# A change to a kernel

A Trainium2 kernel in Tile. Each change is traced through the code before it is run; then its result is given, and at the end why.

## The inputs

The reference program's inputs, by name, type and shape:

~~~text
L0_attn_x: float32 [8, 256, 128]
L0_attn_W_q: float32 [128, 128]
L0_attn_W_k: float32 [128, 128]
L0_attn_W_v: float32 [128, 128]
L0_ffn_Wr1: float32 [128, 64]
L0_ffn_br1: float32 [64]
L0_ffn_ln_scale: float32 [64]
L0_ffn_ln_bias: float32 [64]
L0_ffn_Wr2: float32 [64, 8]
L0_ffn_br2: float32 [8]
L0_ffn_W1: float32 [8, 128, 1024]
L0_ffn_b1: float32 [8, 1024]
L0_ffn_W2: float32 [8, 512, 128]
L0_ffn_b2: float32 [8, 128]
L1_attn_conv1_w: float32 [512, 1, 5]
L1_attn_conv1_b: float32 [512]
L1_attn_conv2_w: float32 [128, 4, 5]
L1_attn_conv2_b: float32 [128]
L1_attn_ln0_g: float32 [128]
L1_attn_ln0_b: float32 [128]
L1_attn_Wq: float32 [4, 128, 128]
L1_attn_bq: float32 [4, 128]
L1_attn_Wk: float32 [4, 128, 128]
L1_attn_bk: float32 [4, 128]
L1_attn_Wv: float32 [4, 128, 128]
L1_attn_bv: float32 [4, 128]
L1_attn_lnA_g: float32 [4, 128]
L1_attn_lnA_b: float32 [4, 128]
L1_attn_W1: float32 [128, 512]
L1_attn_b1: float32 [512]
L1_attn_W2: float32 [512, 128]
L1_attn_b2: float32 [128]
L1_attn_ln2_g: float32 [128]
L1_attn_ln2_b: float32 [128]
L1_ffn_w1_w: float32 [512, 128]
L1_ffn_w1_s: float32 [512]
L1_ffn_w2_w: float32 [512, 128]
L1_ffn_w2_s: float32 [512]
L1_ffn_h1_w: float32 [512, 512]
L1_ffn_h1_s: float32 [512]
L1_ffn_h2_w: float32 [512, 512]
L1_ffn_h2_s: float32 [512]
L1_ffn_w3_w: float32 [128, 512]
L1_ffn_w3_s: float32 [128]
~~~

## The kernel

This version passes the check below.

~~~python
from contextlib import ExitStack
import numpy as np
import concourse.bass as bass
import concourse.tile as tile
from concourse import mybir
from concourse._compat import with_exitstack
from concourse.masks import make_identity
F32 = mybir.dt.float32
I32 = mybir.dt.int32
AF = mybir.ActivationFunctionType
ALU = mybir.AluOpType
AX = mybir.AxisListType
PSUM = bass.MemoryType.PSUM
P = 128
B, N, D = 8, 256, 128
T = B * N
NB = 4
TB = T // NB
NT = TB // P
BB = TB // N
E, F = 8, 512
FC = F // P
R = 64
L, NH = 4, 16
HD = D // NH
J, KW = 4, 5
PADN = N + KW - 1
_COLS = [
    ("b1", E * 2 * FC), ("b2", E), ("conv1_w", J * KW), ("conv1_b", J), ("conv2_w", J * KW), ("conv2_b", 1),
    ("bq", L), ("fb1", FC), ("fb2", 1), ("w1_s", FC), ("w2_s", FC), ("h1_s", FC), ("h2_s", FC), ("w3_s", 1),
]
_ROWS = [
    ("br1", R), ("br2", E), ("ln0_g", D), ("ln0_b", D), ("lnA_g", L * D), ("lnA_b", L * D),
    ("bkv", L * 2 * D), ("ln2_g", D), ("ln2_b", D),
]
_TABS = [
    ("cosT", N), ("sinT", N), ("cos", N // P * D), ("ssin", N // P * D), ("rot", D), ("heads", D), ("head", NH), ("rev", E),
]
def _offsets(spec):
    at, found = 0, {}
    for name, n in spec:
        found[name] = (at, at + n)
        at += n
    return found, at
COLS, N_COLS = _offsets(_COLS)
ROWS, N_ROWS = _offsets(_ROWS)
TABS, N_TABS = _offsets(_TABS)
def _tables():
    inv = np.float32(1.0) / np.float32(10000.0) ** (np.arange(0, D, 2, dtype=np.float32) / np.float32(D))
    freqs = np.repeat(np.arange(N, dtype=np.float32)[:, None] * inv[None, :], 2, axis=-1).astype(np.float32)
    cos, sin = np.cos(freqs), np.sin(freqs)
    ssin = sin * np.where(np.arange(D) % 2 == 0, -1.0, 1.0).astype(np.float32)
    rot = np.zeros((D, D), np.float32)
    even = np.arange(0, D, 2)
    rot[even + 1, even] = -1.0
    rot[even, even + 1] = 1.0
    head = (np.arange(D)[:, None] // HD == np.arange(NH)[None, :]).astype(np.float32)
    heads = np.repeat(head, HD, axis=1) / np.float32(N)
    def by_token(a):
        return a.reshape(N // P, P, D).transpose(1, 0, 2).reshape(P, -1)
    parts = {
        "cosT": cos.T, "sinT": sin.T, "cos": by_token(cos), "ssin": by_token(ssin), "rot": rot, "heads": heads,
        "head": head, "rev": np.tile(np.arange(E, 0, -1, dtype=np.float32), (P, 1)),
    }
    tabs = np.concatenate([parts[n] for n, _ in _TABS], axis=1).astype(np.float32)
    sel = np.zeros((E, E, P), np.float32)
    sel[np.arange(E), np.arange(E), :] = 1.0
    return np.ascontiguousarray(tabs), sel
@with_exitstack
def tile_network(ctx: ExitStack, tc: tile.TileContext, a: dict, out: bass.AP):
    nc = tc.nc
    const = ctx.enter_context(tc.tile_pool(name="const", bufs=1))
    stream = ctx.enter_context(tc.tile_pool(name="stream", bufs=12))
    feat = ctx.enter_context(tc.tile_pool(name="feat", bufs=8))
    hidp = ctx.enter_context(tc.tile_pool(name="hid", bufs=3))
    tmpp = ctx.enter_context(tc.tile_pool(name="tmp", bufs=10))
    expp = ctx.enter_context(tc.tile_pool(name="experts", bufs=3))
    small = ctx.enter_context(tc.tile_pool(name="small", bufs=4))
    psp = ctx.enter_context(tc.tile_pool(name="ps", bufs=8, space=PSUM))
    def res():
        return stream.tile([P, NT, D], F32, tag="res", name="res")
    def featT():
        return feat.tile([P, TB], F32, tag="featT", name="featT")
    def hidden():
        return hidp.tile([P, J * BB * PADN], F32, tag="hid", name="hid")
    def tmp():
        return tmpp.tile([P, TB], F32, tag="tmp", name="tmp")
    def ps():
        return psp.tile([P, TB], F32, tag="ps", name="ps")
    def by_tile(ap, n=NT):
        return ap.rearrange("p (i d) -> p i d", i=n)
    def load(shape, src, tag, eng=None):
        t = const.tile(shape, F32, tag=tag, name=tag)
        (eng or nc.sync).dma_start(out=t, in_=src)
        return t
    ident = const.tile([P, P], F32, tag="ident", name="ident")
    make_identity(nc, ident)
    xs = []
    for blk in range(NB):
        x = res()
        nc.sync.dma_start(
            out=x, in_=a["x"][blk * TB : (blk + 1) * TB, :].rearrange("(i p) d -> p i d", p=P)
        )
        xs.append(x)
    wqkv = load([P, 3 * D], a["wqkv"], "wqkv", nc.gpsimd)
    wr1 = load([P, R], a["Wr1"], "wr1", nc.gpsimd)
    wr2 = load([R, E], a["Wr2"], "wr2", nc.gpsimd)
    lnr = load([R, 2], a["lnr"], "lnr", nc.gpsimd)
    cols = load([P, N_COLS], a["cols"], "cols", nc.gpsimd)
    rows = load([P, N_ROWS], a["rows"].partition_broadcast(P), "rows", nc.gpsimd)
    sel = load([E, E, P], a["sel"], "sel", nc.gpsimd)
    tabs = load([P, N_TABS], a["tabs"], "tabs", nc.gpsimd)
    experts = {}
    def load_expert(e):
        w1 = expp.tile([P, 2 * F], F32, tag="w1", name="w1")
        w2 = expp.tile([P, FC, D], F32, tag="w2", name="w2")
        nc.sync.dma_start(out=w1, in_=a["W1"][e])
        nc.sync.dma_start(out=w2, in_=a["W2"][e].rearrange("(c p) d -> p c d", p=P))
        experts[e] = (w1, w2)
    for e in range(2):
        load_expert(e)
    wq = load([P, L, D], a["Wq"].rearrange("l d c -> d l c"), "wq", nc.gpsimd)
    wkv = const.tile([P, L, 2, D], F32, tag="wkv", name="wkv")
    nc.gpsimd.dma_start(out=wkv[:, :, 0, :], in_=a["Wk"].rearrange("l d c -> d l c"))
    nc.gpsimd.dma_start(out=wkv[:, :, 1, :], in_=a["Wv"].rearrange("l d c -> d l c"))
    fw1 = load([P, F], a["fW1"], "fw1", nc.gpsimd)
    fw2 = load([P, FC, D], a["fW2"].rearrange("(c p) d -> p c d", p=P), "fw2", nc.gpsimd)
    g1 = load([P, F], a["w1T"], "g1", nc.gpsimd)
    g2 = load([P, F], a["w2T"], "g2", nc.gpsimd)
    gh1 = load([P, FC, F], a["h1T"].rearrange("(c p) o -> p c o", p=P), "gh1", nc.gpsimd)
    gh2 = load([P, FC, F], a["h2T"].rearrange("(c p) o -> p c o", p=P), "gh2", nc.gpsimd)
    g3 = load([P, FC, D], a["w3T"].rearrange("(c p) o -> p c o", p=P), "g3", nc.gpsimd)
    ones = const.tile([P, P], F32, tag="ones", name="ones")
    nc.gpsimd.memset(ones, 1.0 / N)
    def col(name, i=0):
        at = COLS[name][0] + i
        return cols[:, at : at + 1]
    def row(name, i=0, n=None):
        at, end = ROWS[name]
        n = n or end - at
        return rows[:, at + i * n : at + (i + 1) * n]
    def tab(name):
        return tabs[:, TABS[name][0] : TABS[name][1]]
    diag = const.tile([P, J * KW, P], F32, tag="diag", name="diag")
    for i in range(J * KW):
        nc.gpsimd.tensor_scalar_mul(diag[:, i, :], ident, col("conv1_w", i))
    def rsqrt(src, n, op, scalar):
        v = small.tile([P, n], F32, tag=f"rs_v{n}", name="rs_v")
        nc.vector.tensor_scalar(v, src, scalar, None, op)
        half = small.tile([P, n], I32, tag=f"rs_i{n}", name="rs_i")
        nc.vector.tensor_single_scalar(half, v.bitcast(I32), 1, ALU.logical_shift_right)
        y = small.tile([P, n], F32, tag=f"rs_y{n}", name="rs_y")
        nc.vector.tensor_scalar(y.bitcast(I32), half, -1.0, float(0x5F3759DF), ALU.mult, ALU.add)
        nc.vector.tensor_scalar(v, v, -0.5, None, ALU.mult)
        t = small.tile([P, n], F32, tag=f"rs_t{n}", name="rs_t")
        for _ in range(3):
            nc.vector.tensor_mul(t, y, v)
            nc.vector.tensor_mul(t, t, y)
            nc.vector.scalar_tensor_tensor(y, t, 1.5, y, ALU.add, ALU.mult)
        return y
    def layernorm(dst, src, eps, g=None, b=None):
        width = src.shape[-1]
        stats = small.tile([P, NT, 6], F32, tag="stats", name="stats")
        mv = small.tile([P, NT, 2], F32, tag="mv", name="mv")
        for i in range(NT):
            nc.vector.bn_stats(stats[:, i, :], src[:, i, :])
            nc.vector.bn_aggr(mv[:, i, :], stats[:, i, :])
        rstd = rsqrt(mv[:, :, 1], NT, ALU.add, eps)
        for i in range(NT):
            nc.vector.tensor_scalar(
                dst[:, i, :], src[:, i, :], mv[:, i, 0:1], rstd[:, i : i + 1], ALU.subtract, ALU.mult
            )
        if g is not None:
            shape = [P, NT, width]
            nc.vector.tensor_mul(dst, dst, g.unsqueeze(1).to_broadcast(shape))
            nc.gpsimd.tensor_add(dst, dst, b.unsqueeze(1).to_broadcast(shape))
    def transposed(src):
        p = ps()
        for i in range(NT):
            nc.tensor.transpose(p[:, i * P : (i + 1) * P], src[:, i, :], ident)
        return p
    def to_feat(src):
        p = transposed(src)
        t = featT()
        nc.scalar.copy(t, p)
        return t
    def to_tokens(srcT):
        p = ps()
        for i in range(NT):
            nc.tensor.transpose(p[:, i * P : (i + 1) * P], srcT[:, i * P : (i + 1) * P], ident)
        return by_tile(p)
    def dense(w, src, n_in=1):
        p = ps()
        for c in range(n_in):
            nc.tensor.matmul(p, lhsT=w(c), rhs=src(c), start=(c == 0), stop=(c == n_in - 1))
        return p
    def attention0(x):
        xT = to_feat(x)
        qkv = hidden()[:, : NT * 3 * D].rearrange("p (i s d) -> p i s d", i=NT, s=3)
        sums = small.tile([P, NT, 2], F32, tag="sums", name="sums")
        for i in range(NT):
            p = ps()
            nc.tensor.matmul(p[:, : 3 * D], lhsT=xT[:, i * P : (i + 1) * P], rhs=wqkv, start=True, stop=True)
            nc.scalar.copy(qkv[:, i].rearrange("p s d -> p (s d)"), p[:, : 3 * D])
        sq = hidden()[:, : NT * 2 * D].rearrange("p (i s d) -> p i s d", i=NT, s=2)
        for i in range(NT):
            nc.vector.tensor_mul(sq[:, i], qkv[:, i, 0:2, :], qkv[:, i, 0:2, :])
        nc.vector.tensor_reduce(sums, sq, AX.X, ALU.add)
        rn = rsqrt(sums.rearrange("p i s -> p (i s)"), 2 * NT, ALU.max, 1e-24)
        kv = by_tile(tmp())
        for i in range(NT):
            nc.vector.scalar_tensor_tensor(
                kv[:, i, :], qkv[:, i, 1, :], rn[:, 2 * i + 1 : 2 * i + 2], qkv[:, i, 2, :], ALU.mult, ALU.mult
            )
        feats = ps()
        tiles = NT // BB
        for b in range(BB):
            for i in range(tiles):
                nc.tensor.matmul(
                    feats[:, b * D : (b + 1) * D], lhsT=ones, rhs=kv[:, b * tiles + i, :],
                    start=(i == 0), stop=(i == tiles - 1),
                )
        s = by_tile(tmp())
        for i in range(NT):
            b = i // tiles
            nc.vector.scalar_tensor_tensor(
                s[:, i, :], qkv[:, i, 0, :], rn[:, 2 * i : 2 * i + 1], feats[:, b * D : (b + 1) * D], ALU.mult, ALU.mult
            )
        nc.vector.tensor_add(s, s, x)
        y = res()
        layernorm(y, s, 1e-5)
        return y
    xs = [attention0(x) for x in xs]
    logits = const.tile([P, NB * NT, E], F32, tag="logits", name="logits")
    xTs = [to_feat(x) for x in xs]
    def router(blk):
        p = ps()[:, : NT * R].rearrange("p (i r) -> p i r", i=NT)
        for i in range(NT):
            nc.tensor.matmul(p[:, i, :], lhsT=xTs[blk][:, i * P : (i + 1) * P], rhs=wr1, start=True, stop=True)
        h = tmp()[:, : NT * R].rearrange("p (i r) -> p i r", i=NT)
        nc.vector.tensor_add(h, p, row("br1").unsqueeze(1).to_broadcast([P, NT, R]))
        hn = tmp()[:, : NT * R].rearrange("p (i r) -> p i r", i=NT)
        layernorm(hn, h, 1e-6)
        pT = ps()
        for i in range(NT):
            nc.tensor.transpose(pT[:R, i * P : (i + 1) * P], hn[:, i, :], ident)
        hT = tmp()
        nc.scalar.activation(hT[:R, :], pT[:R, :], AF.Gelu_apprx_tanh, bias=lnr[:, 1:2], scale=lnr[:, 0:1])
        pl = ps()[:, : NT * E].rearrange("p (i e) -> p i e", i=NT)
        for i in range(NT):
            nc.tensor.matmul(pl[:, i, :], lhsT=hT[:R, i * P : (i + 1) * P], rhs=wr2, start=True, stop=True)
        nc.vector.tensor_add(
            logits[:, blk * NT : (blk + 1) * NT, :], pl, row("br2").unsqueeze(1).to_broadcast([P, NT, E])
        )
    for blk in range(NB):
        router(blk)
    NTT = NB * NT
    wide = [P, NTT, E]
    def every(name):
        return const.tile(wide, F32, tag=name, name=name)
    def each(name):
        return const.tile([P, NTT], F32, tag=name, name=name)
    def spread(v):
        return v.unsqueeze(2).to_broadcast(wide)
    probs, key, top1, top2, rest = every("probs"), every("key"), every("top1"), every("top2"), every("rest")
    m0, m1, m2, km, den = each("m0"), each("m1"), each("m2"), each("km"), each("den")
    rev = tab("rev").unsqueeze(1).to_broadcast(wide)
    nc.vector.tensor_reduce(m0, logits, AX.X, ALU.max)
    nc.vector.tensor_sub(probs, logits, spread(m0))
    nc.scalar.activation(probs, probs, AF.Exp)
    nc.vector.tensor_reduce(den, probs, AX.X, ALU.add)
    nc.vector.reciprocal(den, den)
    nc.vector.tensor_mul(probs, probs, spread(den))
    def top(dst, best, src):
        nc.vector.tensor_reduce(best, src, AX.X, ALU.max)
        nc.vector.tensor_tensor(key, src, spread(best), ALU.is_equal)
        nc.vector.tensor_mul(key, key, rev)
        nc.vector.tensor_reduce(km, key, AX.X, ALU.max)
        nc.vector.tensor_tensor(dst, key, spread(km), ALU.is_equal)
    top(top1, m1, probs)
    nc.vector.scalar_tensor_tensor(rest, top1, -2.0, probs, ALU.mult, ALU.add)
    top(top2, m2, rest)
    nc.vector.tensor_add(den, m1, m2)
    nc.vector.reciprocal(den, den)
    nc.vector.tensor_mul(m1, m1, den)
    nc.vector.tensor_mul(m2, m2, den)
    nc.vector.tensor_mul(top1, top1, spread(m1))
    nc.vector.tensor_mul(top2, top2, spread(m2))
    nc.vector.tensor_add(top1, top1, top2)
    maskT = const.tile([E, NB, TB], F32, tag="maskT", name="maskT")
    for blk in range(NB):
        p = ps()
        for i in range(NT):
            nc.tensor.transpose(p[:E, i * P : (i + 1) * P], top1[:, blk * NT + i, :], ident)
        nc.vector.tensor_copy(maskT[:, blk, :], p[:E, :])
    accs = [const.tile([P, TB], F32, tag=f"acc{blk}", name=f"acc{blk}") for blk in range(NB)]
    def expert_in(e, blk):
        w1, _ = experts[e]
        g = hidden()[:, : FC * TB].rearrange("p (c t) -> p c t", c=FC)
        for c in range(FC):
            p2 = dense(lambda _: w1[:, F + c * P : F + (c + 1) * P], lambda _: xTs[blk])
            p1 = dense(lambda _: w1[:, c * P : (c + 1) * P], lambda _: xTs[blk])
            gl = tmp()
            nc.scalar.activation(gl, p2, AF.Gelu_apprx_tanh, bias=col("b1", e * 2 * FC + FC + c))
            nc.vector.scalar_tensor_tensor(g[:, c, :], p1, col("b1", e * 2 * FC + c), gl, ALU.add, ALU.mult)
        return g
    def expert_out(e, blk, g):
        _, w2 = experts[e]
        mp = dense(lambda _: sel[:, e, :], lambda _: maskT[:, blk, :])
        m = tmp()
        nc.scalar.copy(m, mp)
        y = dense(lambda c: w2[:, c, :], lambda c: g[:, c, :], FC)
        if e == 0:
            nc.vector.scalar_tensor_tensor(accs[blk], y, col("b2", e), m, ALU.add, ALU.mult)
        else:
            ym = tmp()
            nc.vector.scalar_tensor_tensor(ym, y, col("b2", e), m, ALU.add, ALU.mult)
            nc.vector.tensor_add(accs[blk], accs[blk], ym)
    pending = None
    for e in range(E):
        if e + 2 < E:
            load_expert(e + 2)
        for blk in range(NB):
            g = expert_in(e, blk)
            if pending is not None:
                expert_out(*pending)
            pending = (e, blk, g)
    expert_out(*pending)
    def finish_experts(blk):
        s = by_tile(tmp())
        nc.vector.tensor_add(s, to_tokens(accs[blk]), xs[blk])
        y = res()
        layernorm(y, s, 1e-5)
        return y
    xs = [finish_experts(blk) for blk in range(NB)]
    def conv(x):
        xp = tmpp.tile([P, BB, PADN], F32, tag="xp", name="xp", bufs=2)
        h1 = hidden().rearrange("p (j b n) -> p j b n", j=J, b=BB)
        for t in (xp, h1):
            nc.gpsimd.memset(t[..., 0:2], 0.0)
            nc.gpsimd.memset(t[..., N + 2 : N + 4], 0.0)
        nc.scalar.copy(xp[:, :, 2 : N + 2], transposed(x).rearrange("p (b n) -> p b n", b=BB))
        for j in range(J):
            p = ps()
            for k in range(KW):
                nc.tensor.matmul(
                    p, lhsT=diag[:, j * KW + k, :], rhs=xp[:, :, k : k + N], start=(k == 0), stop=(k == KW - 1)
                )
            nc.scalar.activation(
                h1[:, j, :, 2 : N + 2], p.rearrange("p (b n) -> p b n", b=BB), AF.Gelu, bias=col("conv1_b", j)
            )
        acc = tmp()
        ab = acc.rearrange("p (b n) -> p b n", b=BB)
        for j in range(J):
            for k in range(KW):
                src, w = h1[:, j, :, k : k + N], col("conv2_w", j * KW + k)
                if j == k == 0:
                    nc.vector.tensor_scalar(ab, src, w, col("conv2_b"), ALU.mult, ALU.add)
                else:
                    nc.vector.scalar_tensor_tensor(ab, src, w, ab, ALU.mult, ALU.add)
        s = by_tile(tmp())
        nc.vector.tensor_add(s, to_tokens(acc), x)
        h = res()
        layernorm(h, s, 1e-12, row("ln0_g"), row("ln0_b"))
        return h
    hs = [conv(x) for x in xs]
    tiles = NT // BB
    per_batch = [P, BB, N]
    def linear_attention(l, h):
        hT = to_feat(h)
        q = tmp()
        nc.scalar.activation(q, dense(lambda _: wq[:, l, :], lambda _: hT), AF.Gelu, bias=col("bq", l))
        nc.gpsimd.tensor_scalar_add(q, q, 0.21)
        qr = tmp()
        qs = tmp()
        cosT = tab("cosT").unsqueeze(1).to_broadcast(per_batch)
        sinT = tab("sinT").unsqueeze(1).to_broadcast(per_batch)
        nc.gpsimd.tensor_mul(qr.rearrange("p (b n) -> p b n", b=BB), q.rearrange("p (b n) -> p b n", b=BB), cosT)
        nc.vector.tensor_mul(
            qs.rearrange("p (b n) -> p b n", b=BB),
            dense(lambda _: tab("rot"), lambda _: q).rearrange("p (b n) -> p b n", b=BB),
            sinT,
        )
        nc.vector.tensor_add(qr, qr, qs)
        kv = hidden()[:, : NT * 2 * D].rearrange("p (i s d) -> p i s d", i=NT, s=2)
        bkv = row("bkv", l, 2 * D).unsqueeze(1).to_broadcast([P, 2, 2 * D])
        for i in range(0, NT, 2):
            p = ps()
            for n in range(2):
                nc.tensor.matmul(
                    p[:, n * 2 * D : (n + 1) * 2 * D], lhsT=hT[:, (i + n) * P : (i + n + 1) * P],
                    rhs=wkv[:, l].rearrange("p s d -> p (s d)"), start=True, stop=True,
                )
            nc.vector.tensor_add(
                kv[:, i : i + 2].rearrange("p i s d -> p i (s d)"), p.rearrange("p (i c) -> p i c", i=2), bkv
            )
        k = tmp()
        nc.scalar.activation(by_tile(k), kv[:, :, 0, :], AF.Gelu)
        kr, ks = tmp(), tmp()
        kb = k.rearrange("p (b n) -> p b n", b=BB)
        cos = tab("cos").unsqueeze(1).to_broadcast(per_batch)
        nc.vector.scalar_tensor_tensor(kr.rearrange("p (b n) -> p b n", b=BB), kb, 0.21, cos, ALU.add, ALU.mult)
        pairs = k.rearrange("p (b n two) -> p b n two", b=BB, two=2)
        outs = ks.rearrange("p (b n two) -> p b n two", b=BB, two=2)
        ssin = tab("ssin").rearrange("p (n two) -> p n two", two=2)
        for side in range(2):
            nc.vector.scalar_tensor_tensor(
                outs[:, :, :, side], pairs[:, :, :, 1 - side], 0.21,
                ssin[:, :, side].unsqueeze(1).to_broadcast([P, BB, N // 2]), ALU.add, ALU.mult,
            )
        nc.gpsimd.tensor_add(kr, kr, ks)
        pm, pkv = ps(), ps()
        for b in range(BB):
            for i in range(tiles):
                t = b * tiles + i
                nc.tensor.matmul(
                    pm[:, b : b + 1], lhsT=k[:, t * P : (t + 1) * P], rhs=ones[:, 0:1],
                    start=(i == 0), stop=(i == tiles - 1),
                )
        for b in range(BB):
            for i in range(tiles):
                t = b * tiles + i
                nc.tensor.matmul(
                    pkv[:, b * D : (b + 1) * D], lhsT=kr[:, t * P : (t + 1) * P], rhs=kv[:, t, 1, :],
                    start=(i == 0), stop=(i == tiles - 1),
                )
        mean = small.tile([P, BB], F32, tag="mean", name="mean")
        nc.vector.tensor_scalar_add(mean, pm[:, :BB], 0.21)
        means = small.tile([P, BB, NH], F32, tag="means", name="means")
        for b in range(BB):
            nc.vector.tensor_scalar_mul(means[:, b, :], tab("head"), mean[:, b : b + 1])
        kvh = tmpp.tile([P, BB, D], F32, tag="kvh", name="kvh", bufs=3)
        nc.vector.tensor_mul(
            kvh, pkv[:, : BB * D].rearrange("p (b d) -> p b d", b=BB),
            tab("heads").unsqueeze(1).to_broadcast([P, BB, D]),
        )
        po, pd = ps(), ps()
        for i in range(NT):
            nc.tensor.matmul(
                pd[:, i * NH : (i + 1) * NH], lhsT=q[:, i * P : (i + 1) * P], rhs=means[:, i // tiles, :],
                start=True, stop=True,
            )
        for i in range(NT):
            nc.tensor.matmul(
                po[:, i * P : (i + 1) * P], lhsT=qr[:, i * P : (i + 1) * P], rhs=kvh[:, i // tiles, :],
                start=True, stop=True,
            )
        z = small.tile([P, NT * NH], F32, tag="z", name="z")
        nc.vector.tensor_scalar_add(z, pd[:, : NT * NH], 1e-6)
        nc.vector.reciprocal(z, z)
        s = tmp()
        nc.vector.tensor_mul(
            s.rearrange("p (h d) -> p h d", d=HD), po.rearrange("p (h d) -> p h d", d=HD),
            z.unsqueeze(2).to_broadcast([P, NT * NH, HD]),
        )
        s = by_tile(s)
        nc.vector.tensor_add(s, s, h)
        y = res()
        layernorm(y, s, 1e-12, row("lnA_g", l, D), row("lnA_b", l, D))
        return y
    for l in range(L):
        hs = [linear_attention(l, h) for h in hs]
    def ffn(h, x):
        hT = to_feat(h)
        f = hidden()[:, : FC * TB].rearrange("p (c t) -> p c t", c=FC)
        for c in range(FC):
            p = dense(lambda _: fw1[:, c * P : (c + 1) * P], lambda _: hT)
            nc.scalar.activation(f[:, c, :], p, AF.Gelu, bias=col("fb1", c))
        p = dense(lambda c: fw2[:, c, :], lambda c: f[:, c, :], FC)
        o = tmp()
        nc.scalar.activation(o, p, AF.Identity, bias=col("fb2"))
        s = by_tile(tmp())
        nc.vector.tensor_add(s, to_tokens(o), h)
        n = by_tile(tmp())
        layernorm(n, s, 1e-12, row("ln2_g"), row("ln2_b"))
        nc.vector.tensor_add(n, n, x)
        y = res()
        layernorm(y, n, 1e-5)
        return y
    xs = [ffn(h, x) for h, x in zip(hs, xs)]
    def gated(x):
        xT = to_feat(x)
        h = hidden()[:, : FC * TB].rearrange("p (c t) -> p c t", c=FC)
        for c in range(FC):
            p1 = dense(lambda _: g1[:, c * P : (c + 1) * P], lambda _: xT)
            p2 = dense(lambda _: g2[:, c * P : (c + 1) * P], lambda _: xT)
            t = tmp()
            nc.scalar.activation(t, p1, AF.Silu, scale=col("w1_s", c))
            nc.vector.scalar_tensor_tensor(h[:, c, :], p2, col("w2_s", c), t, ALU.mult, ALU.mult)
        return h
    def deeper(h, w, scale):
        o = hidden()[:, : FC * TB].rearrange("p (c t) -> p c t", c=FC)
        for c in range(FC):
            p = dense(lambda i: w[:, i, c * P : (c + 1) * P], lambda i: h[:, i, :], FC)
            nc.scalar.activation(o[:, c, :], p, AF.Gelu, scale=col(scale, c))
        return o
    for blk in range(NB):
        h = gated(xs[blk])
        h = deeper(h, gh1, "h1_s")
        h = deeper(h, gh2, "h2_s")
        o = tmp()
        nc.scalar.activation(o, dense(lambda c: g3[:, c, :], lambda c: h[:, c, :], FC), AF.Copy, scale=col("w3_s"))
        s = by_tile(tmp())
        nc.vector.tensor_add(s, to_tokens(o), xs[blk])
        y = res()
        layernorm(y, s, 1e-5)
        nc.sync.dma_start(
            out=out[blk * TB : (blk + 1) * TB, :].rearrange("(i p) d -> p i d", p=P), in_=y
        )
def _laid_out(v):
    def by_col(x):
        return x.reshape(-1, P).T
    cols = {
        "b1": by_col(v["L0_ffn_b1"]), "b2": by_col(v["L0_ffn_b2"]),
        "conv1_w": v["L1_attn_conv1_w"].reshape(P, J * KW), "conv1_b": v["L1_attn_conv1_b"].reshape(P, J),
        "conv2_w": v["L1_attn_conv2_w"].reshape(P, J * KW), "conv2_b": v["L1_attn_conv2_b"].reshape(P, 1),
        "bq": by_col(v["L1_attn_bq"]), "fb1": by_col(v["L1_attn_b1"]), "fb2": by_col(v["L1_attn_b2"]),
        "w1_s": by_col(v["L1_ffn_w1_s"]), "w2_s": by_col(v["L1_ffn_w2_s"]), "h1_s": by_col(v["L1_ffn_h1_s"]),
        "h2_s": by_col(v["L1_ffn_h2_s"]), "w3_s": by_col(v["L1_ffn_w3_s"]),
    }
    rows = {
        "br1": v["L0_ffn_br1"], "br2": v["L0_ffn_br2"], "ln0_g": v["L1_attn_ln0_g"], "ln0_b": v["L1_attn_ln0_b"],
        "lnA_g": v["L1_attn_lnA_g"], "lnA_b": v["L1_attn_lnA_b"],
        "bkv": np.concatenate([v["L1_attn_bk"], v["L1_attn_bv"]], axis=1),
        "ln2_g": v["L1_attn_ln2_g"], "ln2_b": v["L1_attn_ln2_b"],
    }
    tabs, sel = _tables()
    return {
        "x": v["L0_attn_x"].reshape(T, D),
        "wqkv": np.concatenate([v["L0_attn_W_q"].T, v["L0_attn_W_k"].T, v["L0_attn_W_v"].T], axis=1),
        "Wr1": v["L0_ffn_Wr1"], "Wr2": v["L0_ffn_Wr2"],
        "lnr": np.stack([v["L0_ffn_ln_scale"], v["L0_ffn_ln_bias"]], axis=1),
        "cols": np.concatenate([cols[n] for n, _ in _COLS], axis=1),
        "rows": np.concatenate([rows[n].reshape(-1) for n, _ in _ROWS]),
        "sel": sel, "tabs": tabs,
        "W1": v["L0_ffn_W1"], "W2": v["L0_ffn_W2"],
        "Wq": v["L1_attn_Wq"], "Wk": v["L1_attn_Wk"], "Wv": v["L1_attn_Wv"],
        "fW1": v["L1_attn_W1"], "fW2": v["L1_attn_W2"],
        "w1T": v["L1_ffn_w1_w"].T, "w2T": v["L1_ffn_w2_w"].T, "h1T": v["L1_ffn_h1_w"].T,
        "h2T": v["L1_ffn_h2_w"].T, "w3T": v["L1_ffn_w3_w"].T,
    }
def kernel(**inputs):
    import concourse.bacc as _bacc
    from concourse.bass_utils import run_bass_kernel_spmd as _run
    nc = _bacc.Bacc("TRN2", target_bir_lowering=False, num_devices=1)
    arrays, aps = {}, {}
    for name, x in _laid_out({n: np.asarray(x) for n, x in inputs.items()}).items():
        x = np.ascontiguousarray(x)
        arrays[f"in_{name}_dram"] = x
        aps[name] = nc.dram_tensor(f"in_{name}_dram", x.shape, mybir.dt.from_np(x.dtype), kind="ExternalInput").ap()
    out = nc.dram_tensor("out_0_dram", (T, D), F32, kind="ExternalOutput").ap()
    with tile.TileContext(nc) as tc:
        tile_network(tc, aps, out)
    r = _run(nc, [arrays], core_ids=[0])
    return r.results[0]["out_0_dram"].reshape(B, N, D)
~~~

## The check

Each version is built for the chip and then run in the instruction-level simulator with its race detector on. The run must end, and the outputs must be finite and agree with the reference within bounds. A version can fail by a data race, a semaphore race, a deadlock, NaN or inf, wrong values, a read of memory that it has not written, or a refusal by the build. The simulator fills memory that was never written with NaN and refuses most reads of bytes that still belong to an earlier tile. Tile gives a tile its slot at its first write; tiles of one tag take their slots in the order in which the code first writes them, while other ready work may be reordered; a deadlock over slots is found when the kernel is built.

## Change 1, to the kernel above

~~~diff
--- before.py
+++ after.py
@@ -72,11 +72,13 @@
     const = ctx.enter_context(tc.tile_pool(name="const", bufs=1))
     stream = ctx.enter_context(tc.tile_pool(name="stream", bufs=12))
     feat = ctx.enter_context(tc.tile_pool(name="feat", bufs=8))
-    hidp = ctx.enter_context(tc.tile_pool(name="hid", bufs=3))
-    tmpp = ctx.enter_context(tc.tile_pool(name="tmp", bufs=10))
-    expp = ctx.enter_context(tc.tile_pool(name="experts", bufs=3))
-    small = ctx.enter_context(tc.tile_pool(name="small", bufs=4))
+    hidp = ctx.enter_context(tc.tile_pool(name="hid", bufs=4))
+    small = ctx.enter_context(tc.tile_pool(name="small", bufs=6))
     psp = ctx.enter_context(tc.tile_pool(name="ps", bufs=8, space=PSUM))
+    first = ctx.enter_context(ExitStack())
+    once = first.enter_context(tc.tile_pool(name="once", bufs=1))
+    expp = first.enter_context(tc.tile_pool(name="experts", bufs=2))
+    tmpp = first.enter_context(tc.tile_pool(name="tmp", bufs=10))
     def res():
         return stream.tile([P, NT, D], F32, tag="res", name="res")
     def featT():
@@ -89,10 +91,21 @@
         return psp.tile([P, TB], F32, tag="ps", name="ps")
     def by_tile(ap, n=NT):
         return ap.rearrange("p (i d) -> p i d", i=n)
-    def load(shape, src, tag, eng=None):
-        t = const.tile(shape, F32, tag=tag, name=tag)
-        (eng or nc.sync).dma_start(out=t, in_=src)
+    def load(shape, src, tag, pool=const):
+        t = pool.tile(shape, F32, tag=tag, name=tag)
+        nc.gpsimd.dma_start(out=t, in_=src)
         return t
+    def interleaved(chains):
+        chains = list(chains)
+        results, going = [None] * len(chains), list(range(len(chains)))
+        while going:
+            for i in list(going):
+                try:
+                    next(chains[i])
+                except StopIteration as end:
+                    results[i] = end.value
+                    going.remove(i)
+        return results
     ident = const.tile([P, P], F32, tag="ident", name="ident")
     make_identity(nc, ident)
     xs = []
@@ -102,14 +115,14 @@
             out=x, in_=a["x"][blk * TB : (blk + 1) * TB, :].rearrange("(i p) d -> p i d", p=P)
         )
         xs.append(x)
-    wqkv = load([P, 3 * D], a["wqkv"], "wqkv", nc.gpsimd)
-    wr1 = load([P, R], a["Wr1"], "wr1", nc.gpsimd)
-    wr2 = load([R, E], a["Wr2"], "wr2", nc.gpsimd)
-    lnr = load([R, 2], a["lnr"], "lnr", nc.gpsimd)
-    cols = load([P, N_COLS], a["cols"], "cols", nc.gpsimd)
-    rows = load([P, N_ROWS], a["rows"].partition_broadcast(P), "rows", nc.gpsimd)
-    sel = load([E, E, P], a["sel"], "sel", nc.gpsimd)
-    tabs = load([P, N_TABS], a["tabs"], "tabs", nc.gpsimd)
+    wqkv = load([P, 3 * D], a["wqkv"], "wqkv", once)
+    wr1 = load([P, R], a["Wr1"], "wr1", once)
+    wr2 = load([R, E], a["Wr2"], "wr2", once)
+    lnr = load([R, 2], a["lnr"], "lnr", once)
+    cols = load([P, N_COLS], a["cols"], "cols")
+    rows = load([P, N_ROWS], a["rows"].partition_broadcast(P), "rows")
+    sel = load([E, E, P], a["sel"], "sel", once)
+    tabs = load([P, N_TABS], a["tabs"], "tabs")
     experts = {}
     def load_expert(e):
         w1 = expp.tile([P, 2 * F], F32, tag="w1", name="w1")
@@ -119,17 +132,17 @@
         experts[e] = (w1, w2)
     for e in range(2):
         load_expert(e)
-    wq = load([P, L, D], a["Wq"].rearrange("l d c -> d l c"), "wq", nc.gpsimd)
+    wq = load([P, L, D], a["Wq"].rearrange("l d c -> d l c"), "wq")
     wkv = const.tile([P, L, 2, D], F32, tag="wkv", name="wkv")
     nc.gpsimd.dma_start(out=wkv[:, :, 0, :], in_=a["Wk"].rearrange("l d c -> d l c"))
     nc.gpsimd.dma_start(out=wkv[:, :, 1, :], in_=a["Wv"].rearrange("l d c -> d l c"))
-    fw1 = load([P, F], a["fW1"], "fw1", nc.gpsimd)
-    fw2 = load([P, FC, D], a["fW2"].rearrange("(c p) d -> p c d", p=P), "fw2", nc.gpsimd)
-    g1 = load([P, F], a["w1T"], "g1", nc.gpsimd)
-    g2 = load([P, F], a["w2T"], "g2", nc.gpsimd)
-    gh1 = load([P, FC, F], a["h1T"].rearrange("(c p) o -> p c o", p=P), "gh1", nc.gpsimd)
-    gh2 = load([P, FC, F], a["h2T"].rearrange("(c p) o -> p c o", p=P), "gh2", nc.gpsimd)
-    g3 = load([P, FC, D], a["w3T"].rearrange("(c p) o -> p c o", p=P), "g3", nc.gpsimd)
+    fw1 = load([P, F], a["fW1"], "fw1")
+    fw2 = load([P, FC, D], a["fW2"].rearrange("(c p) d -> p c d", p=P), "fw2")
+    g1 = load([P, F], a["w1T"], "g1")
+    g2 = load([P, F], a["w2T"], "g2")
+    gh1 = load([P, FC, F], a["h1T"].rearrange("(c p) o -> p c o", p=P), "gh1")
+    gh2 = load([P, FC, F], a["h2T"].rearrange("(c p) o -> p c o", p=P), "gh2")
+    g3 = load([P, FC, D], a["w3T"].rearrange("(c p) o -> p c o", p=P), "g3")
     ones = const.tile([P, P], F32, tag="ones", name="ones")
     nc.gpsimd.memset(ones, 1.0 / N)
     def col(name, i=0):
@@ -196,17 +209,20 @@
         return p
     def attention0(x):
         xT = to_feat(x)
+        yield
         qkv = hidden()[:, : NT * 3 * D].rearrange("p (i s d) -> p i s d", i=NT, s=3)
         sums = small.tile([P, NT, 2], F32, tag="sums", name="sums")
         for i in range(NT):
             p = ps()
             nc.tensor.matmul(p[:, : 3 * D], lhsT=xT[:, i * P : (i + 1) * P], rhs=wqkv, start=True, stop=True)
             nc.scalar.copy(qkv[:, i].rearrange("p s d -> p (s d)"), p[:, : 3 * D])
-        sq = hidden()[:, : NT * 2 * D].rearrange("p (i s d) -> p i s d", i=NT, s=2)
+        yield
+        sq = once.tile([P, NT, 2, D], F32, tag="sq", name="sq", bufs=2)
         for i in range(NT):
             nc.vector.tensor_mul(sq[:, i], qkv[:, i, 0:2, :], qkv[:, i, 0:2, :])
         nc.vector.tensor_reduce(sums, sq, AX.X, ALU.add)
         rn = rsqrt(sums.rearrange("p i s -> p (i s)"), 2 * NT, ALU.max, 1e-24)
+        yield
         kv = by_tile(tmp())
         for i in range(NT):
             nc.vector.scalar_tensor_tensor(
@@ -220,6 +236,7 @@
                     feats[:, b * D : (b + 1) * D], lhsT=ones, rhs=kv[:, b * tiles + i, :],
                     start=(i == 0), stop=(i == tiles - 1),
                 )
+        yield
         s = by_tile(tmp())
         for i in range(NT):
             b = i // tiles
@@ -230,8 +247,8 @@
         y = res()
         layernorm(y, s, 1e-5)
         return y
-    xs = [attention0(x) for x in xs]
-    logits = const.tile([P, NB * NT, E], F32, tag="logits", name="logits")
+    xs = interleaved(attention0(x) for x in xs)
+    logits = once.tile([P, NB * NT, E], F32, tag="logits", name="logits")
     xTs = [to_feat(x) for x in xs]
     def router(blk):
         p = ps()[:, : NT * R].rearrange("p (i r) -> p i r", i=NT)
@@ -239,27 +256,29 @@
             nc.tensor.matmul(p[:, i, :], lhsT=xTs[blk][:, i * P : (i + 1) * P], rhs=wr1, start=True, stop=True)
         h = tmp()[:, : NT * R].rearrange("p (i r) -> p i r", i=NT)
         nc.vector.tensor_add(h, p, row("br1").unsqueeze(1).to_broadcast([P, NT, R]))
+        yield
         hn = tmp()[:, : NT * R].rearrange("p (i r) -> p i r", i=NT)
         layernorm(hn, h, 1e-6)
+        yield
         pT = ps()
         for i in range(NT):
             nc.tensor.transpose(pT[:R, i * P : (i + 1) * P], hn[:, i, :], ident)
         hT = tmp()
         nc.scalar.activation(hT[:R, :], pT[:R, :], AF.Gelu_apprx_tanh, bias=lnr[:, 1:2], scale=lnr[:, 0:1])
+        yield
         pl = ps()[:, : NT * E].rearrange("p (i e) -> p i e", i=NT)
         for i in range(NT):
             nc.tensor.matmul(pl[:, i, :], lhsT=hT[:R, i * P : (i + 1) * P], rhs=wr2, start=True, stop=True)
         nc.vector.tensor_add(
             logits[:, blk * NT : (blk + 1) * NT, :], pl, row("br2").unsqueeze(1).to_broadcast([P, NT, E])
         )
-    for blk in range(NB):
-        router(blk)
+    interleaved(router(blk) for blk in range(NB))
     NTT = NB * NT
     wide = [P, NTT, E]
     def every(name):
-        return const.tile(wide, F32, tag=name, name=name)
+        return once.tile(wide, F32, tag=name, name=name)
     def each(name):
-        return const.tile([P, NTT], F32, tag=name, name=name)
+        return once.tile([P, NTT], F32, tag=name, name=name)
     def spread(v):
         return v.unsqueeze(2).to_broadcast(wide)
     probs, key, top1, top2, rest = every("probs"), every("key"), every("top1"), every("top2"), every("rest")
@@ -287,13 +306,7 @@
     nc.vector.tensor_mul(top1, top1, spread(m1))
     nc.vector.tensor_mul(top2, top2, spread(m2))
     nc.vector.tensor_add(top1, top1, top2)
-    maskT = const.tile([E, NB, TB], F32, tag="maskT", name="maskT")
-    for blk in range(NB):
-        p = ps()
-        for i in range(NT):
-            nc.tensor.transpose(p[:E, i * P : (i + 1) * P], top1[:, blk * NT + i, :], ident)
-        nc.vector.tensor_copy(maskT[:, blk, :], p[:E, :])
-    accs = [const.tile([P, TB], F32, tag=f"acc{blk}", name=f"acc{blk}") for blk in range(NB)]
+    accs = [once.tile([P, TB], F32, tag=f"acc{blk}", name=f"acc{blk}") for blk in range(NB)]
     def expert_in(e, blk):
         w1, _ = experts[e]
         g = hidden()[:, : FC * TB].rearrange("p (c t) -> p c t", c=FC)
@@ -316,25 +329,37 @@
             ym = tmp()
             nc.vector.scalar_tensor_tensor(ym, y, col("b2", e), m, ALU.add, ALU.mult)
             nc.vector.tensor_add(accs[blk], accs[blk], ym)
-    pending = None
+    maskT = once.tile([E, NB, TB], F32, tag="maskT", name="maskT")
+    def transpose_mask(blk):
+        p = ps()
+        for i in range(NT):
+            nc.tensor.transpose(p[:E, i * P : (i + 1) * P], top1[:, blk * NT + i, :], ident)
+        nc.vector.tensor_copy(maskT[:, blk, :], p[:E, :])
+    pending = []
     for e in range(E):
-        if e + 2 < E:
-            load_expert(e + 2)
+        if e > 0 and e + 1 < E:
+            load_expert(e + 1)
         for blk in range(NB):
-            g = expert_in(e, blk)
-            if pending is not None:
-                expert_out(*pending)
-            pending = (e, blk, g)
-    expert_out(*pending)
+            pending.append((e, blk, expert_in(e, blk)))
+            if len(pending) > 2:
+                done = pending.pop(0)
+                if done[0] == 0:
+                    transpose_mask(done[1])
+                expert_out(*done)
+    for step in pending:
+        expert_out(*step)
     def finish_experts(blk):
         s = by_tile(tmp())
         nc.vector.tensor_add(s, to_tokens(accs[blk]), xs[blk])
+        yield
         y = res()
         layernorm(y, s, 1e-5)
         return y
-    xs = [finish_experts(blk) for blk in range(NB)]
+    xs = interleaved(finish_experts(blk) for blk in range(NB))
+    first.close()
+    tmpp = ctx.enter_context(tc.tile_pool(name="tmp1", bufs=28))
     def conv(x):
-        xp = tmpp.tile([P, BB, PADN], F32, tag="xp", name="xp", bufs=2)
+        xp = tmpp.tile([P, BB, PADN], F32, tag="xp", name="xp", bufs=4)
         h1 = hidden().rearrange("p (j b n) -> p j b n", j=J, b=BB)
         for t in (xp, h1):
             nc.gpsimd.memset(t[..., 0:2], 0.0)
@@ -349,6 +374,7 @@
             nc.scalar.activation(
                 h1[:, j, :, 2 : N + 2], p.rearrange("p (b n) -> p b n", b=BB), AF.Gelu, bias=col("conv1_b", j)
             )
+            yield
         acc = tmp()
         ab = acc.rearrange("p (b n) -> p b n", b=BB)
         for j in range(J):
@@ -358,30 +384,21 @@
                     nc.vector.tensor_scalar(ab, src, w, col("conv2_b"), ALU.mult, ALU.add)
                 else:
                     nc.vector.scalar_tensor_tensor(ab, src, w, ab, ALU.mult, ALU.add)
+            yield
         s = by_tile(tmp())
         nc.vector.tensor_add(s, to_tokens(acc), x)
         h = res()
         layernorm(h, s, 1e-12, row("ln0_g"), row("ln0_b"))
         return h
-    hs = [conv(x) for x in xs]
+    hs = interleaved(conv(x) for x in xs)
     tiles = NT // BB
     per_batch = [P, BB, N]
     def linear_attention(l, h):
         hT = to_feat(h)
+        yield
         q = tmp()
         nc.scalar.activation(q, dense(lambda _: wq[:, l, :], lambda _: hT), AF.Gelu, bias=col("bq", l))
         nc.gpsimd.tensor_scalar_add(q, q, 0.21)
-        qr = tmp()
-        qs = tmp()
-        cosT = tab("cosT").unsqueeze(1).to_broadcast(per_batch)
-        sinT = tab("sinT").unsqueeze(1).to_broadcast(per_batch)
-        nc.gpsimd.tensor_mul(qr.rearrange("p (b n) -> p b n", b=BB), q.rearrange("p (b n) -> p b n", b=BB), cosT)
-        nc.vector.tensor_mul(
-            qs.rearrange("p (b n) -> p b n", b=BB),
-            dense(lambda _: tab("rot"), lambda _: q).rearrange("p (b n) -> p b n", b=BB),
-            sinT,
-        )
-        nc.vector.tensor_add(qr, qr, qs)
         kv = hidden()[:, : NT * 2 * D].rearrange("p (i s d) -> p i s d", i=NT, s=2)
         bkv = row("bkv", l, 2 * D).unsqueeze(1).to_broadcast([P, 2, 2 * D])
         for i in range(0, NT, 2):
@@ -394,6 +411,18 @@
             nc.vector.tensor_add(
                 kv[:, i : i + 2].rearrange("p i s d -> p i (s d)"), p.rearrange("p (i c) -> p i c", i=2), bkv
             )
+        yield
+        qr, qs = tmp(), tmp()
+        cosT = tab("cosT").unsqueeze(1).to_broadcast(per_batch)
+        sinT = tab("sinT").unsqueeze(1).to_broadcast(per_batch)
+        nc.gpsimd.tensor_mul(qr.rearrange("p (b n) -> p b n", b=BB), q.rearrange("p (b n) -> p b n", b=BB), cosT)
+        nc.vector.tensor_mul(
+            qs.rearrange("p (b n) -> p b n", b=BB),
+            dense(lambda _: tab("rot"), lambda _: q).rearrange("p (b n) -> p b n", b=BB),
+            sinT,
+        )
+        nc.vector.tensor_add(qr, qr, qs)
+        yield
         k = tmp()
         nc.scalar.activation(by_tile(k), kv[:, :, 0, :], AF.Gelu)
         kr, ks = tmp(), tmp()
@@ -409,6 +438,7 @@
                 ssin[:, :, side].unsqueeze(1).to_broadcast([P, BB, N // 2]), ALU.add, ALU.mult,
             )
         nc.gpsimd.tensor_add(kr, kr, ks)
+        yield
         pm, pkv = ps(), ps()
         for b in range(BB):
             for i in range(tiles):
@@ -429,11 +459,12 @@
         means = small.tile([P, BB, NH], F32, tag="means", name="means")
         for b in range(BB):
             nc.vector.tensor_scalar_mul(means[:, b, :], tab("head"), mean[:, b : b + 1])
-        kvh = tmpp.tile([P, BB, D], F32, tag="kvh", name="kvh", bufs=3)
+        kvh = tmpp.tile([P, BB, D], F32, tag="kvh", name="kvh", bufs=4)
         nc.vector.tensor_mul(
             kvh, pkv[:, : BB * D].rearrange("p (b d) -> p b d", b=BB),
             tab("heads").unsqueeze(1).to_broadcast([P, BB, D]),
         )
+        yield
         po, pd = ps(), ps()
         for i in range(NT):
             nc.tensor.matmul(
@@ -445,6 +476,7 @@
                 po[:, i * P : (i + 1) * P], lhsT=qr[:, i * P : (i + 1) * P], rhs=kvh[:, i // tiles, :],
                 start=True, stop=True,
             )
+        yield
         z = small.tile([P, NT * NH], F32, tag="z", name="z")
         nc.vector.tensor_scalar_add(z, pd[:, : NT * NH], 1e-6)
         nc.vector.reciprocal(z, z)
@@ -455,29 +487,33 @@
         )
         s = by_tile(s)
         nc.vector.tensor_add(s, s, h)
+        yield
         y = res()
         layernorm(y, s, 1e-12, row("lnA_g", l, D), row("lnA_b", l, D))
         return y
     for l in range(L):
-        hs = [linear_attention(l, h) for h in hs]
+        hs = interleaved(linear_attention(l, h) for h in hs)
     def ffn(h, x):
         hT = to_feat(h)
         f = hidden()[:, : FC * TB].rearrange("p (c t) -> p c t", c=FC)
         for c in range(FC):
             p = dense(lambda _: fw1[:, c * P : (c + 1) * P], lambda _: hT)
             nc.scalar.activation(f[:, c, :], p, AF.Gelu, bias=col("fb1", c))
+        yield
         p = dense(lambda c: fw2[:, c, :], lambda c: f[:, c, :], FC)
         o = tmp()
         nc.scalar.activation(o, p, AF.Identity, bias=col("fb2"))
         s = by_tile(tmp())
         nc.vector.tensor_add(s, to_tokens(o), h)
+        yield
         n = by_tile(tmp())
         layernorm(n, s, 1e-12, row("ln2_g"), row("ln2_b"))
         nc.vector.tensor_add(n, n, x)
+        yield
         y = res()
         layernorm(y, n, 1e-5)
         return y
-    xs = [ffn(h, x) for h, x in zip(hs, xs)]
+    xs = interleaved(ffn(h, x) for h, x in zip(hs, xs))
     def gated(x):
         xT = to_feat(x)
         h = hidden()[:, : FC * TB].rearrange("p (c t) -> p c t", c=FC)
~~~

### Trace

1. The diff, hunk by hunk.
- Pools: `hid` 3→4, `small` 4→6; `once` (1), `experts` (3→2) and `tmp` (10) move into the stack `first`.
- `load` takes a pool; `interleaved` advances generators round-robin.
- `wqkv`, `wr1`, `wr2`, `lnr`, `sel` go to `once`; other loads stay in `const` on gpsimd.
- `attention0`: four yields; `sq` becomes a `once` tile, bufs=2.
- `router`: three yields; `logits`, `every`, `each`, `accs`, `maskT` go to `once`.
- Expert loop: `load_expert(e + 1)` for e>0, `pending` two deep, `transpose_mask` delayed.
- `first.close()`, new pool `tmp1` (28); `xp` bufs 4.
- `conv`, `linear_attention` (the `qr` block moved, `kvh` bufs 4), `ffn`: yields.

2. Sizes. TB=512, NT=4, BB=2. `res`, `featT`, `tmp` are 2048 B per partition; `hid` is 4·2·260·4 = 8320 B; each `ps` is one bank.

3. Lasting SBUF, in bytes.
- `const`: ident 512; cols 142·4=568; rows (64+8+256+1024+1024+256)·4=10528; tabs (256+256+256+256+128+128+16+8)·4=5216; wq 2048; wkv 4096; fw1, fw2, g1, g2, g3 10240; gh1, gh2 16384; ones 512; diag 10240. Sum 60344.
- `stream` 24576, `feat` 16384, `hid` 33280.
- `small` per slot: rs·4 64, rs·8 128, stats 96, mv 32, sums 32, mean 8, means 128, z 256 = 744; times 6 = 4464, near 5000 with padding.
- Total about 139600.

4. First phase. `once`: wqkv 1536, wr1 256, wr2 32, lnr 8, sel 4096, sq 8192, logits 512, five wide 2560, five narrow 320, accs 8192, maskT 8192 = 33896. `experts` 2·6144 = 12288; `tmp` 20480. With step 3: about 206300. The Trainium skill, "SBUF — State Buffer", gives about 208 KiB usable, 212992 B; the margin is over 6 KiB.

5. Second phase. `tmp1`: 28·2048 = 57344, `xp` 4·2080 = 8320, `kvh` 4·1024 = 4096; 69760. With step 3: 139600 + 69760 = 209360, about 3,500 B under the about 208 KiB. This counts on `first.close()` having returned 66664 B; its three pools are the last opened, so they close in reverse order. It fits narrowly.

6. Does anything of `first` get read after the close? `interleaved(finish_experts...)` runs all generators to the end before `first.close()`, so `accs` and `s` are fully traced; `xs` live in `stream`. `tmp()` looks up `tmpp` in the enclosing function at call time and so finds `tmp1` afterwards. `conv` reads `diag`, `cols`, `rows`; attention reads `ones`, `tabs`: all `const`.

7. `attention0` across four blocks. Stage 2 holds four `qkv`: `hid` 4 of 4, and `sq` no longer asks for a fifth. `sq` is written and reduced within one stage, so block 2 reuses block 0's slot after its `tensor_reduce`; shape [P,4,2,128] equals the old view. `sums` gets four of six. `rn` (tag `rs_y8`) lives to the last stage: four of six. `feats` crosses a yield: 4 banks of 8. `tmp`: four `kv`, four `s`, at most 8 of 10. `res`: 4+4 of 12.

8. `router`. Live `tmp`: four `h`, then four `hn` (8); the `h` are dead once `layernorm` has run, so four `hT` find room. Each block writes its own `logits[:, blk*4:(blk+1)*4, :]`, and all precede `tensor_reduce(m0, logits...)`.

9. Can `w1`/`w2` with two slots deadlock? At the top of e=1, `load_expert(2)` needs expert 0's slots. `w1(0)` was last read in `expert_in(0,3)`, already traced. `w2(0)` is still read by `expert_out(0,2)` and `(0,3)`, traced after `expert_in(1,0)` and `(1,1)`. Those need `w1(1)`, `xTs`, `sel`, `maskT`: nothing from expert 2, and nothing from the sync queue behind the waiting DMA. `experts[0]` keeps its own dict entry. So the `w2(2)` load waits, and its first reader `expert_out(2,0)` comes later. At e=6, `load_expert(7)` waits likewise on `(5,2)`, `(5,3)`; at e=7 there is no load. Experts 0..7 are all loaded and no cycle forms.

10. `pending` and `maskT`. e=0: blk0 and blk1 are appended; blk2 makes three, pop (0,0); blk3 pops (0,1); (1,0) pops (0,2); (1,1) pops (0,3). Each has `done[0] == 0`, so `transpose_mask(blk)` writes `maskT[:, blk, :]` just before `expert_out` reads it, and `accs[blk]` is first written by the e==0 branch. The tail `for step in pending` handles (7,2), (7,3). Live `g`: three of four `hid` slots.

11. `conv`. Four `xp` and four `h1` live at once: 4 of 4 each. The memsets of columns 0:2 and 258:260 and the copy into 2:258 sit in the first stage. Each `p` is consumed before its yield. `res`: four `xs` and four `hs`.

12. `linear_attention`, `tmp` count. q, qr, qs, k, kr, ks, s is seven per block, 28 in all, equal to bufs; `qs` and `ks` die earlier. `kv` holds `hid` 4 of 4 until the `pkv` matmuls; the previous users are finished. The moved `qr` block reads only `q` and `tabs`, written a stage earlier. `means` four of six, `kvh` four of four.

13. PSUM in that function. `pm`, `pkv` are consumed within their stage, in separate banks as before. `po`, `pd` cross a yield: 2·4 = 8 banks, the whole pool. Does the following stage ask for a ninth? It holds `tensor_scalar_add(z, pd...)`, `reciprocal`, `tensor_mul(s, po...)`, `tensor_add(s, s, h)`: no `ps()`. Block 3's `po`, `pd` need the earlier `pm`/`pkv` banks, whose readers need only `mean`, `means`, `kvh` slots, all available. The next `ps()` is the next layer's `to_feat`, which depends on `y` anyway. `res` holds at most xs 4 plus one of `h` and `y` per block, 8 of 12: `h` dies before `y` is written.

14. `ffn`. Four `f` in `hid`; the lambdas close over `c` and are called at once inside `dense`. `p` and `to_tokens(o)` are read within their stage. `gated` and `deeper` use three `hid` tiles, as unchanged code with one more slot.

15. Engines and waits. No new operand kind appears; gpsimd touches no PSUM. There are no hand-written semaphores, and the removed `maskT` loop carried none; Tile derives ordering from the traced accesses, each of which still follows its writer.

16. Weighing. No fault was found. The tight places are the second-phase SBUF total (about 3.5 KiB spare), the eight banks held by `po`/`pd`, and the `w2` slot reused while two `expert_out` calls are still pending. The riskiest new access is `maskT[:, blk, :]`, closed by `if done[0] == 0: transpose_mask(done[1])`. Should anything fail, space at build ranks first, then a slot deadlock. The forecast is a pass.

Verdict before the run: it passes the check (chance of passing: 73 in 100).

### Result

The version passed the check.

## Why change 1 passed

A near version deadlocked:

~~~text
DeadlockException: Deadlock detected!
Tile xp_2357 (needed by I-2359, InstMemset from kernel.py::365) is waiting for a slot of tag 'xp' (without tag= or offset=, a tile's tag is its name) of pool 'tmp1' (bufs=2); all of that tag's slots are held by xp_2319, xp_2338.
If the tiles on a line above must be live at the same time, raise bufs= for their tag or give some of them another tag.
  line 588, in kernel: with tile.TileContext(nc) as tc:
~~~

From that version to this one:

~~~diff
--- before.py
+++ after.py
@@ -360,5 +360,5 @@
     tmpp = ctx.enter_context(tc.tile_pool(name="tmp1", bufs=28))
     def conv(x):
-        xp = tmpp.tile([P, BB, PADN], F32, tag="xp", name="xp", bufs=2)
+        xp = tmpp.tile([P, BB, PADN], F32, tag="xp", name="xp", bufs=4)
         h1 = hidden().rearrange("p (j b n) -> p j b n", j=J, b=BB)
         for t in (xp, h1):
@@ -460,5 +460,5 @@
         for b in range(BB):
             nc.vector.tensor_scalar_mul(means[:, b, :], tab("head"), mean[:, b : b + 1])
-        kvh = tmpp.tile([P, BB, D], F32, tag="kvh", name="kvh", bufs=3)
+        kvh = tmpp.tile([P, BB, D], F32, tag="kvh", name="kvh", bufs=4)
         nc.vector.tensor_mul(
             kvh, pkv[:, : BB * D].rearrange("p (b d) -> p b d", b=BB),
~~~

The weakest place was slot counts under `interleaved`. A tile written before a `yield` and read after it is live in all `NB` = 4 chains at once, so four slots are the safe count for its tag if no other tile of that tag is live beside it, as with `xp`. The rule comes from the code, and the message states it: tiles of one tag that must be live at the same time need enough `bufs=` for their tag, or some of them another tag.

In `conv`, `xp` is first written by `nc.gpsimd.memset(t[..., 0:2], 0.0)` in the first stage and read by `rhs=xp[:, :, k : k + N]` for every `j`, with a `yield` after each. The line that keeps it right is `tag="xp", name="xp", bufs=4`.

The near version had `bufs=2`. Its memset I-2359 for `xp_2357` waited while `xp_2319` and `xp_2338` held both slots. Their readers for `j` = 1..3 are traced after the third chain's first stage and depend on it through the first-write order of tag `ps`: their `p` tiles are first written after the third chain's `p` for `j` = 0, whose matmul reads the waiting `xp`. The original kernel also had `bufs=2`, but `[conv(x) for x in xs]` traced every reader of one `xp` before the next. The deadlock was found at build, so no program reached a chip.

`kvh` crosses a `yield` too and went from 3 to 4; whether 3 alone deadlocks is not run. The simulator pass settles nothing about the chip.

The trace in hindsight. Step 11 decided it: four `xp` and four `h1` live, against `bufs=4` each. Steps 12 and 13 closed `kvh` (4 of 4) and the eight `po`/`pd` banks. Step 3 is false in one count: `_COLS` adds up to 143 columns, not 142, so `cols` takes 572 B and `const` 60348 B, not 60344; the 4 B do not change the rounded total of 139600. The other byte sums recount as given: 4464, 33896, 69760. Steps 3 to 5 rested on a guess for padding ("near 5000") and step 5 on `first.close()` returning 66664 B; the successful build settles that both phases fit. The run also settles the `w2` reuse of step 9 and the full PSUM pool of step 13. Step 16 did not list `xp` among the tight places, although the near version failed there.

To carry over. When per-block functions become generators advanced round-robin, count for each pool tag, at each `yield`, the tiles written before that `yield` and read after it, multiply by the number of chains, add the tiles that a stage holds besides, and compare with that tag's `bufs`, including per-tile `bufs=` overrides such as `xp` and `kvh`.
